# A change to a kernel

A Trainium2 kernel in raw Bass. Each change is traced through the code before it is run; then its result is given, and at the end why.

## The inputs

The reference program's inputs, by name, type and shape:

~~~text
x: float32 [50000, 256]
src: int32 [75000]
dst: int32 [75000]
L0_gnn_W1: float32 [256, 256]
L0_gnn_b1: float32 [256]
L0_gnn_W2: float32 [256, 256]
L0_gnn_b2: float32 [256]
L0_gnn_a: float32 [1]
L1_gnn_W_s: float32 [256, 8, 32]
L1_gnn_b_s: float32 [8, 32]
L1_gnn_W_r: float32 [256, 8, 32]
L1_gnn_b_r: float32 [8, 32]
L1_gnn_a_w: float32 [32]
L1_gnn_a_b: float32 [1]
L2_gnn_W: float32 [256, 128]
L2_gnn_att_src: float32 [4, 32]
L2_gnn_att_dst: float32 [4, 32]
L2_gnn_bias: float32 [128]
L2_gnn_Wp: float32 [128, 256]
L2_gnn_bp: float32 [256]
L3_gnn_W: float32 [256, 256]
L3_gnn_att_src: float32 [4, 64]
L3_gnn_att_dst: float32 [4, 64]
L3_gnn_bias: float32 [256]
~~~

## The kernel

This version passes the check below. Parts that the changes do not touch are left out, as marked.

~~~python
from contextlib import ExitStack
import numpy as np
import concourse.bass as bass
from concourse import mybir
P = 128
TILES = 4
ROWS = TILES * P
F32 = mybir.dt.float32
I32 = mybir.dt.int32
ALU = mybir.AluOpType
ACT = mybir.ActivationFunctionType
AX = mybir.AxisListType
FAR = float(2 ** 20)
# ... lines 14 to 23 stand in the diff
    def __init__(self, nc, ctx):
        self.nc, self.ctx, self.sems, self.base = nc, ctx, {}, {}
    def sem(self, name):
        if name not in self.sems:
            self.sems[name] = self.ctx.enter_context(self.nc.semaphore("s_" + name))
            self.base[name] = 0
        return self.sems[name]
class Phase:
    def __init__(self, flow, n_groups):
        self.flow, self.n, self.queue, self.made = flow, n_groups, {}, {}
        self.lag, self.place = 0, 0
    def at(self, lag, place=0):
        self.lag, self.place = lag, place
# ... lines 37 to 54 stand in the diff
            if q.g - back < 0:
                return
# ... lines 57 to 77 stand in the diff
        items = sorted(items, key=lambda i: (i[0], -i[1]))
        last = max(i[1] for i in items)
        hi = (self.n - 1) // RING * RING
        lo = min(-(-(last + RING) // RING) * RING, hi)
        def static(j):
            for i in items:
                if 0 <= j - i[1] < self.n:
                    self.one(eng, Group((j - i[1]) // RING, (j - i[1]) % RING), i)
        for j in range(lo):
            static(j)
        if hi > lo:
            with eng.Fori(lo // RING, hi // RING) as lap:
                for r in range(RING):
                    for i in items:
                        back, slot = (r - i[1]) // RING, (r - i[1]) % RING
                        self.one(eng, Group(lap + back if back else lap, slot), i)
        for j in range(hi, self.n + last):
            static(j)
    def run(self, nc):
        with nc.Block() as block:
            marks = {"sp": block.sync, "pool": block.gpsimd, "pe": block.tensor, "dve": block.vector, "act": block.scalar}
            for name, mark in marks.items():
                items = self.queue.get(name, [])
                if not items:
# ... lines 102 to 117 stand in the diff
    n, feat = a["x"].shape
    e = a["src"].shape[0]
    links = e - n
    ng = -(-n // ROWS)
    nt = ng * TILES
    last_base = n - ROWS
    kf = feat // P
    V, S, G, T, D = nc.vector, nc.scalar, nc.gpsimd, nc.tensor, nc.sync
    def dram(name, shape, dt=F32):
        return nc.dram_tensor(name, shape, dt, kind="Internal").ap()
    ctx = ExitStack()
    with ctx:
        def sb(name, shape, dt=F32):
            return ctx.enter_context(nc.sbuf_tensor(name, shape, dt))
        flow = Flow(nc, ctx)
# ... lines 133 to 140 left out
        x1 = dram("x1", [n, feat])
        x2 = dram("x2", [n, feat])
# ... lines 143 to 145 left out
        heads1, cols1 = a["L1_gnn_W_s"].shape[1:]
# ... lines 147 to 152 left out
        ident = sb("ident", [P, P])
        iota_row = sb("iota_row", [P, P])
# ... lines 155 to 157 left out
        link_src = sb("link_src", [P, nt], I32)
# ... lines 159 to 174 left out
        w_snd = weight("w_snd", [P, kf, feat], chunks(a["L1_gnn_W_s"].rearrange("d h k -> d (h k)")))
        w_rcv = weight("w_rcv", [P, kf, feat], chunks(a["L1_gnn_W_r"].rearrange("d h k -> d (h k)")))
        w_g2 = weight("w_g2", [P, kf, f2], chunks(a["L2_gnn_W"]))
        w_p2 = weight("w_p2", [P, feat], a["L2_gnn_Wp"])
# ... lines 179 to 184 left out
        a_b = weight("a_b", [P, 1], spread(a["L1_gnn_a_b"], 1))
        b_g2 = weight("b_g2", [P, f2], spread(a["L2_gnn_bias"], f2))
        b_p2 = weight("b_p2", [P, feat], spread(a["L2_gnn_bp"], feat))
# ... lines 188 to 194 left out
        s_w, s_c = flow.sem("weights"), flow.sem("const")
# ... lines 196 to 200 left out
        with ExitStack() as tmp:
            def tb(name, shape, dt=F32):
                return tmp.enter_context(nc.sbuf_tensor(name, shape, dt))
# ... lines 204 to 225 left out
            s_e, s_pad, s_v = flow.sem("edges"), flow.sem("pad"), flow.sem("setup")
            with nc.Block() as block:
# ... lines 228 to 233 left out
                def _(eng):
# ... lines 235 to 254 left out
                def _(eng):
# ... lines 256 to 271 left out
                    eng.iota(iota_i[:, P:P + 1], [[0, 1]], base=0, channel_multiplier=1).then_inc(s_c, 1)
# ... lines 273 to 276 left out
                def _(eng):
# ... lines 278 to 307 left out
            s_cnt = flow.sem("count")
            s_stage, s_sent = flow.sem("stage"), [flow.sem("sent0"), flow.sem("sent1")]
            thr = tb("thr", [P, counts * rounds])
            with nc.Block() as block:
                @block.vector
                def _(eng):
# ... lines 314 to 333 left out
                def _(eng):
                    with eng.Fori(0, rounds) as r:
                        for half in range(2):
                            eng.wait_ge(s_stage, r * 2 + half + 1)
                            eng.sem_inc(flow.sem("passed"), 1)
                            for k in range(STAGE):
                                eng.indirect_dma_start(
                                    out=link_recs, out_offset=bass.IndirectOffsetOnAxis(ap=pos_stage[:, half, k:k + 1], axis=0),
                                    in_=rec_stage[:, half, k, :], in_offset=None,
                                    bounds_check=links - 1, oob_is_err=False).then_inc(s_sent[half], 16)
                    for half in range(2):
                        eng.wait_ge(s_sent[half], rounds * 16 * STAGE)
            s_q, s_got = flow.sem("first"), [flow.sem("got0"), flow.sem("got1")]
            s_back = flow.sem("back")
            pads = P * raw - e
            full_rounds = nt // step_cols
            extra = -(-(nt - full_rounds * step_cols) // STAGE)
            got = tb("got", [P, 2, STAGE, 4])
            with nc.Block() as block:
                @block.tensor
                def _(eng):
                    T.matmul(bank(0, 1)[:, 0:nt], ones[:], below[:, 0:nt], start=True, stop=True).then_inc(s_q, 1)
                @block.vector
                def _(eng):
# ... lines 358 to 365 left out
                    def take(b, half, r):
                        eng.wait_ge(s_got[half], (r + 1) * (16 * STAGE))
                        V.tensor_copy(recs_t[:, bass.ds(b, STAGE), :], got[:, half, :, :]).then_inc(s_back, 1)
# ... lines 369 to 377 left out
                    eng.wait_ge(s_back, 2 * full_rounds + extra)
# ... lines 379 to 388 left out
                    V.tensor_copy(link_src[:], tmp_t[:]).then_inc(s_q, 1)
                @block.gpsimd
                def _(eng):
                    def fetch(half, seq):
                        eng.wait_ge(s_stage, 2 * rounds + seq + 1)
                        eng.sem_inc(flow.sem("passed"), 1)
                        for k in range(STAGE):
                            eng.indirect_dma_start(
                                out=got[:, half, k, :], out_offset=None, in_=link_recs,
                                in_offset=bass.IndirectOffsetOnAxis(ap=pos_stage[:, half, k:k + 1], axis=0),
                                bounds_check=links - 1, oob_is_err=False).then_inc(s_got[half], 16)
# ... lines 400 to 405 left out
                    for half in range(2):
                        eng.wait_ge(s_got[half], (full_rounds + (1 if half < extra else 0)) * 16 * STAGE)
# ... lines 408 to 410 left out
            s_tr, s_tc, s_ts = flow.sem("row_tr"), flow.sem("row_cp"), flow.sem("row_st")
            with nc.Block() as block:
                @block.tensor
                def _(eng):
                    for i in range(2 * nb):
# ... lines 416 to 418 left out
                        T.transpose(bank(0, 1)[0:bt, 0:P], t[:, b * bt:(b + 1) * bt], ident[:]).then_inc(s_tr, 1)
                @block.vector
                def _(eng):
                    for i in range(2 * nb):
                        eng.wait_ge(s_tr, i + 1)
                        eng.wait_ge(s_ts, 16 * i)
                        V.tensor_copy(row_t[0:bt, :], bank(0, 1)[0:bt, 0:P]).then_inc(s_tc, 1)
                @block.sync
                def _(eng):
                    for i in range(2 * nb):
                        d = (slot_dst, slot_open)[i // nb]
                        b = i % nb
                        eng.wait_ge(s_tc, i + 1)
# ... lines 432 to 449 stand in the diff
        t3 = sb("t3", [P, TILES, feat])
        z = sb("z", [P, 2 * TILES, feat])
        zv = sb("zv", [P, 2 * TILES, feat])
        res = sb("res", [P, 2, TILES, feat])
        tab_o = sb("tab_o", [P, 2, TILES * wide])
        stats = sb("stats", [P, TILES, 6])
        moments = sb("moments", [P, TILES, 5])
        var_eps = sb("var_eps", [P, TILES])
# ... lines 458 to 461 left out
        norm_v = sb("norm_v", [P, 3, TILES])
        scanned = sb("scanned", [P, 2, P])
        s_init = flow.sem("init")
        with nc.Block() as block:
            @block.gpsimd
            def _(eng):
                eng.memset(got_rows[:], 0.0).then_inc(s_init, 1)
                eng.memset(scanned[:], 0.0).then_inc(s_init, 1)
                eng.wait_ge(s_init, 2)
        def rows(t, q):
            r0 = min(q.g * ROWS, last_base) if q.static else None
            sl = slice(r0, r0 + ROWS) if q.static else bass.ds(q.g * ROWS, ROWS)
            return t[sl, :].rearrange("(k p) f -> p k f", p=P)
        def tiles(q, k=None):
            c0, m = (q.g * TILES, TILES) if k is None else (q.g * TILES + k, 1)
            return slice(c0, c0 + m) if q.static else bass.ds(c0, m)
# ... lines 478 to 495 stand in the diff
                def tr(q, h=h):
                    for k in range(m):
                        for c in range(chunks_):
                            o = (k * chunks_ + c) * P
                            i = T.transpose(ps[:, o:o + P], src(q)[:, h * m + k, c * P:(c + 1) * P], ident[:])
# ... lines 501 to 512 stand in the diff
                        o = (k * chunks_ + c) * P
                        i = T.matmul(out_, flat[:, o:o + P], w[:, c, :] if chunks_ > 1 else w[:],
                                     start=(c == 0), stop=(c == chunks_ - 1 and extra is None))
                    if extra is not None:
                        i = T.matmul(out_, ident[:], extra(q, k), start=False, stop=True)
                return i
            return mm
        def layer_norm(ph, src, after, dst, dst_free):
            def st(q):
                for k in range(TILES):
                    i = V.bn_stats(stats[:, k, :], src(q)[:, k, :])
                return i
            def halves(q):
                V.tensor_tensor(moments[:, :, 0], stats[:, :, 1], stats[:, :, 4], ALU.add)
                V.tensor_tensor(moments[:, :, 1], stats[:, :, 1], stats[:, :, 4], ALU.subtract)
                return V.tensor_tensor(moments[:, :, 2], stats[:, :, 2], stats[:, :, 5], ALU.add)
            def parts(q):
                V.tensor_scalar(moments[:, :, 3], moments[:, :, 2], 1.0 / feat, EPS, ALU.mult, ALU.add)
                return V.scalar_tensor_tensor(moments[:, :, 4], moments[:, :, 1], 0.25, moments[:, :, 1], ALU.mult, ALU.mult)
            def ln(q):
                for k in range(TILES):
                    i = S.activation(dst(q)[:, k, :], src(q)[:, k, :], ACT.Identity, bias=shift[:, k:k + 1], scale=rstd[:, k:k + 1])
                return i
            ph.step("dve", "stats", after, st)
            ph.step("dve", "halves", [("stats", 0)], halves)
            ph.step("dve", "parts", [("halves", 0)], parts)
            ph.step("dve", "veps", [("parts", 0)], lambda q: V.tensor_tensor(var_eps[:], moments[:, :, 3], moments[:, :, 4], ALU.add))
            ph.step("pool", "rstd", [("veps", 0), ("ln", 1)], lambda q: G.tensor_tensor(rstd[:], var_eps[:], power[:, 0:TILES], ALU.pow))
            ph.step("dve", "shift", [("rstd", 0)], lambda q: V.scalar_tensor_tensor(
                shift[:], moments[:, :, 0], -0.5, rstd[:], ALU.mult, ALU.mult))
            ph.step("act", "ln", [("shift", 0)] + dst_free, ln)
        def grid(ps, width, m=TILES):
            return ps[:, 0:m * width].rearrange("p (k w) -> p k w", k=m)
        def bc(row, width, m=TILES):
            return row[:, 0:width].unsqueeze(1).to_broadcast([P, m, width])
        def hop(table, kind, outs, first=False):
# ... lines 549 to 559 stand in the diff
                for k in range(TILES):
                    o = agg[:, k * feat:(k + 1) * feat]
                    T.matmul(o, sel[:, q.slot, k, :], g[:, k, :], start=True, stop=False)
                    i = T.matmul(o, ident[:], o_rows[:, k, :], start=False, stop=True)
                    if first:
                        i = T.matmul(dn[:, k:k + 1], sel[:, q.slot, k, :], ones[:, 0:1], start=True, stop=True)
                return i
            ph.step("pe", "agg", [("own_t", 0), ("gather", 0), ("sel", 0), ("mean", 1)] + ([("no_link", 1)] if first else []), sum_links)
            if first:
                ph.step("dve", "deg", [("agg", 0)], lambda q: V.tensor_scalar(deg[:], dn[:, 0:TILES], 1.0, None, ALU.add))
                ph.step("dve", "no_link", [("deg", 0)], lambda q: V.tensor_scalar(
                    no_link[:, tiles(q)], dn[:, 0:TILES], 0.5, -BIG, ALU.is_lt, ALU.mult))
                ph.step("dve", "inv", [("deg", 0)], lambda q: V.reciprocal(inv_deg[:, tiles(q)], deg[:]))
            def mean(q):
                for k in range(TILES):
                    i = S.mul(mean_row[:, q.par, k, :], agg[:, k * feat:(k + 1) * feat], inv_deg[:, tiles(q, k)])
                return i
            mean_free = ("st_a", 2) if kind == "hop" else ("up_tr1", 2)
            ph.step("act", "mean", [("agg", 0), mean_free] + ([("inv", 0)] if first else []), mean)
            if kind == "hop":
# ... lines 580 to 592 stand in the diff
            ph.step("act", "neg", [("biased", 0)], lambda q: S.activation(t2[:], t0[:], ACT.Relu, scale=-1.0))
            if kind == "h1":
                ph.step("dve", "prelu", [("neg", 0), ("st_a", 2)], lambda q: V.scalar_tensor_tensor(
                    res[:, q.par], t2[:], neg_slope[:, 0:1], t1[:], ALU.mult, ALU.add))
                ph.dma("act", "st_a", [("prelu", 0)], lambda q: [S.dma_start(rows(outs[0], q), res[:, q.par])])
                ph.run(nc)
# ... lines 599 to 615 stand in the diff
            ph.run(nc)
        small_names = ("maxes", "mx", "d_self", "d_link", "den", "inv", "w_link", "w_self")
# ... lines 618 to 629 stand in the diff
                bank(0, 2), bank(2, 1), bank(3, 1), bank(4, 1), bank(5, 1), bank(6, 1), bank(7, 1))
            if finish == "project":
                agg_ps, o_ps = bank(0, 1), bank(1, 1)
            def field(ps, i):
                return ps[:, P + i * 64:P + i * 64 + hk].rearrange("p (k h) -> p k h", k=TILES)
# ... lines 635 to 666 stand in the diff
            if v2:
                z3 = z[:].rearrange("p k (h c) -> p (k h) c", c=cols)
                ph.step("dve", "z_self", [("own_r", 0), ("own_t", 0), ("z_sum", 1)], lambda q: V.tensor_tensor(
                    z[:, TILES:2 * TILES, :], split(own_t, q.slot, feat), own_r[:, q.par], ALU.add))
                for h in range(2):
                    ph.step("pe", f"spread_r{h}", [("own_r", 0), ("sel_t", 0), ("z_link0", 0) if h else ("z_link1", 1)],
                            each(lambda q: grid(spread_ps, feat, HALF), sel_t, lambda q: own_r[:, q.par], h * HALF, (h + 1) * HALF))
                    ph.step("dve", f"z_link{h}", [(f"spread_r{h}", 0), ("gather", 0)], lambda q, h=h: V.tensor_tensor(
                        z[:, h * HALF:(h + 1) * HALF, :], grid(spread_ps, feat, HALF),
                        split(got_rows, q.slot, feat)[:, h * HALF:(h + 1) * HALF, :], ALU.add))
                ph.step("dve", "leaky", [("z_link1", 0)], lambda q: V.scalar_tensor_tensor(z[:], z[:], 0.01, z[:], ALU.mult, ALU.max))
# ... lines 678 to 706 stand in the diff
            ph.step("pe", "spread_m", [("mx", 0)], each(lambda q: field(max_ps, 2), sel_t, lambda q: tmp["mx"]))
            ph.step("dve", "d_self", [("mx", 0), ("p_self", 1)], lambda q: V.tensor_tensor(tmp["d_self"], ls(q), tmp["mx"], ALU.subtract))
            ph.step("act", "p_self", [("d_self", 0), ("w_self", 2)], lambda q: S.activation(ps_(q), tmp["d_self"], ACT.Exp))
# ... lines 710 to 716 stand in the diff
            ph.step("dve", "den", [("den0", 0)], lambda q: V.tensor_scalar(tmp["den"], tmp["den"], 1e-16 if finish == "project" else 0.0, None, ALU.add))
            ph.step("dve", "inv_d", [("den", 0), ("spread_i", 1)], lambda q: V.reciprocal(tmp["inv"], tmp["den"]))
            ph.step("pe", "spread_i", [("inv_d", 0)], each(lambda q: field(sum_ps, 1), sel_t, lambda q: tmp["inv"]))
            ph.step("dve", "w_self", [("inv_d", 0)], lambda q: V.scalar_tensor_tensor(
                tmp["w_self"], ps_(q), float(loops), tmp["inv"], ALU.mult, ALU.mult))
            ph.step("dve", "w_link", [("spread_i", 0)], lambda q: V.tensor_tensor(tmp["w_link"], pl_(q), field(sum_ps, 1), ALU.mult))
            zl = zv[:, 0:TILES, 0:f]
            zs = zv[:, TILES:2 * TILES, 0:f]
            def heads4(v):
                return v.rearrange("p k (h c) -> p k h c", c=cols)
            ph.step("dve", "v_self", [("w_self", 0), ("agg", 1)], lambda q: V.tensor_tensor(
                heads4(zs), heads4(split(own_t, q.slot, width)[:, :, 0:f]),
                tmp["w_self"].unsqueeze(3).to_broadcast([P, TILES, heads, cols]), ALU.mult))
# ... lines 730 to 765 stand in the diff
            if finish == "x2":
                layer_norm(ph, lambda q: agg_v, [("agg", 0)], lambda q: res[:, q.par], [("st_a", 2), ("t_tr1", 2)])
                ph.dma("act", "st_a", [("ln", 0)], lambda q: [S.dma_start(rows(x2, q), res[:, q.par])])
# ... lines 769 to 782 stand in the diff
                ph.step("dve", "out_b", [("agg", 0), ("relu", 1)], lambda q: V.tensor_tensor(t0[:], agg_v, bc(b_g3, f), ALU.add))
                ph.step("act", "relu", [("out_b", 0), ("x_read", 2)], lambda q: S.activation((t1, t2)[q.par][:], t0[:], ACT.Relu))
                def square(q):
# ... lines 786 to 799 stand in the diff
                ph.dma("act", "st_a", [("ln", 0)], lambda q: [S.dma_start(rows(out, q), res[:, q.par])])
            ph.run(nc)
        hop(a["x"], "hop", [hop_a], first=True)
        hop(hop_a, "h1", [hop_b])
        hop(hop_b, "hop", [hop_a])
        hop(hop_a, "x1", [x1, tab1, recv1])
        gat(x1, tab1, feat, heads1, cols1, 1, "x2", v2=True)
        gat(x2, tab2, w2, heads2, cols2, 2, "project")
# ... lines 808 to 823 left out
~~~

## The check

Each version is built for the chip and then run in the instruction-level simulator with its race detector on. The run must end, and the outputs must be finite and agree with the reference within bounds. A version can fail by a data race, a semaphore race, a deadlock, NaN or inf, wrong values, a read of memory that it has not written, or a refusal by the build. The simulator fills memory that was never written with NaN and refuses most reads of bytes that still belong to an earlier tile.

## Change 1, to the kernel above

~~~diff
--- before.py
+++ after.py
@@ -14,10 +14,10 @@
 BIG = 1.0e30
 EPS = 1e-5
 STAGE = 8
-RING = 4
+RING = 6
 class Group:
     def __init__(self, lap, slot):
-        self.lap, self.slot, self.par = lap, slot, slot % 2
+        self.lap, self.slot, self.tri, self.par = lap, slot, slot % 3, slot % 2
         self.g = RING * lap + slot
         self.static = isinstance(lap, int)
 class Flow:
@@ -37,18 +37,19 @@
     def step(self, engine, name, waits, fn):
         self.flow.sem(name)
         self.put(engine, name, waits, fn, 0)
-    def dma(self, engine, name, waits, fn, count=1):
-        for r in range(RING):
+    def dma(self, engine, name, waits, fn, count=1, depth=2):
+        for r in range(depth):
             self.flow.sem(name + str(r))
-        self.put(engine, name, waits, fn, count)
-    def put(self, engine, name, waits, fn, count):
+        self.put(engine, name, waits, fn, (count, depth))
+    def put(self, engine, name, waits, fn, made):
         assert name not in self.made
-        self.made[name] = count
-        self.queue.setdefault(engine, []).append((self.place, self.lag, name, waits, fn, count))
+        self.made[name] = made
+        self.queue.setdefault(engine, []).append((self.place, self.lag, name, waits, fn, made))
         self.place += 1
-    def landed(self, name, lap, slot, count):
-        s = name + str(slot)
-        return self.flow.sem(s), self.flow.base[s] + (lap + 1) * (16 * count)
+    def landed(self, name, lap, slot):
+        count, depth = self.made[name]
+        s = name + str(slot % depth)
+        return self.flow.sem(s), lap * (RING // depth * 16 * count) + ((slot // depth + 1) * 16 * count + self.flow.base[s])
     def wait(self, eng, q, producer, back):
         k = self.made[producer]
         if q.static and not 0 <= q.g - back < self.n:
@@ -57,21 +58,21 @@
             back = q.g - (self.n - 1)
         if k:
             lap, slot = (q.slot - back) // RING, (q.slot - back) % RING
-            sem, count = self.landed(producer, q.lap + lap if lap else q.lap, slot, k)
+            sem, count = self.landed(producer, q.lap + lap if lap else q.lap, slot)
         else:
             sem, count = self.flow.sem(producer), q.g + (1 - back + self.flow.base[producer])
         eng.wait_ge(sem, count)
     def one(self, eng, q, item):
-        _, _, name, waits, fn, count = item
+        _, _, name, waits, fn, made = item
         for producer, back in waits:
             self.wait(eng, q, producer, back)
         if waits and name == "gather":
             eng.sem_inc(self.flow.sem("passed"), 1)
-        if count and name.startswith("st_") and q.static and q.g == self.n - 1:
+        if made and name.startswith("st_") and q.static and q.g == self.n - 1:
             self.wait(eng, q, name, 1)
-        if count:
+        if made:
             for d in fn(q):
-                d.then_inc(self.flow.sem(name + str(q.slot)), 16)
+                d.then_inc(self.flow.sem(name + str(q.slot % made[1])), 16)
         else:
             fn(q).then_inc(self.flow.sem(name), 1)
     def sweep(self, eng, items):
@@ -102,16 +103,16 @@
                     continue
                 def body(eng, items=items):
                     self.sweep(eng, items)
-                    for _, _, label, _, _, count in items:
-                        if count:
-                            for r in range(RING):
-                                lap = (self.n - 1 - r) // RING
-                                eng.wait_ge(*self.landed(label, lap, r, count))
+                    for _, _, label, _, _, made in items:
+                        if made:
+                            for g in range(self.n - made[1], self.n):
+                                eng.wait_ge(*self.landed(label, g // RING, g % RING))
                 mark(body)
-        for name, count in self.made.items():
-            if count:
-                for r in range(RING):
-                    self.flow.base[name + str(r)] += ((self.n - 1 - r) // RING + 1) * 16 * count
+        for name, made in self.made.items():
+            if made:
+                count, depth = made
+                for r in range(depth):
+                    self.flow.base[name + str(r)] += ((self.n - 1 - r) // depth + 1) * 16 * count
             else:
                 self.flow.base[name] += self.n
 def build_program(nc, a, out):
@@ -432,18 +433,17 @@
                         eng.dma_start(d[b * bt:(b + 1) * bt, :], row_t[0:bt, :]).then_inc(s_ts, 16)
                     eng.wait_ge(s_ts, 16 * 2 * nb)
         wide = max(feat, w2, w3)
-        own_x = sb("own_x", [P, RING, TILES, feat])
+        own_x = sb("own_x", [P, 3, TILES, feat])
         own_t = sb("own_t", [P, RING, TILES * wide])
         got_rows = sb("got_rows", [P, RING, TILES * wide])
         idx = sb("idx", [P, RING, TILES], I32)
         sel = sb("sel", [P, RING, TILES, P])
-        sel_end = sb("sel_end", [P, RING, TILES, P])
+        sel_end = sb("sel_end", [P, 3, TILES, P])
         sel_t = sb("sel_t", [P, RING, TILES, P])
         own_r = sb("own_r", [P, 2, TILES, feat])
         dst_rows = sb("dst_rows", [P, 2, TILES * P])
         opens = sb("opens", [TILES * heads1, 2, P])
-        xt = sb("xt", [P, TILES, kf, P])
-        xt_b = sb("xt_b", [P, TILES, kf, P])
+        xt = sb("xt", [P, 2, TILES * feat])
         t0 = sb("t0", [P, TILES, feat])
         t1 = sb("t1", [P, TILES, feat])
         t2 = sb("t2", [P, TILES, feat])
@@ -478,18 +478,17 @@
         def split(t, par, width):
             return t[:, par, 0:TILES * width].rearrange("p (k w) -> p k w", k=TILES)
         HALF = TILES // 2
-        def fetch_links(ph, table, width, done):
+        def fetch_links(ph, table, width, done, sel_done):
             ph.at(0)
-            ph.step("dve", "idx", [("gather", 4)], lambda q: V.tensor_copy(idx[:, q.slot, :], link_src[:, tiles(q)]))
-            ph.dma("pool", "gather", [("idx", 0), (done, 4)], lambda q: [
+            ph.step("dve", "idx", [("gather", 6)], lambda q: V.tensor_copy(idx[:, q.slot, :], link_src[:, tiles(q)]))
+            ph.dma("pool", "gather", [("idx", 0), (done, 6)], lambda q: [
                 G.indirect_dma_start(out=got_rows[:, q.slot, k * width:(k + 1) * width], out_offset=None, in_=table,
                                      in_offset=bass.IndirectOffsetOnAxis(ap=idx[:, q.slot, k:k + 1], axis=0),
-                                     bounds_check=n - 1, oob_is_err=False) for k in range(TILES)], count=TILES)
-            ph.step("dve", "sel", [(done, 4)], lambda q: V.tensor_tensor(
+                                     bounds_check=n - 1, oob_is_err=False) for k in range(TILES)], count=TILES, depth=RING)
+            ph.step("dve", "sel", [(sel_done, 6)], lambda q: V.tensor_tensor(
                 sel[:, q.slot], iota_row[:].unsqueeze(1).to_broadcast([P, TILES, P]),
                 link_dst[:, tiles(q)].unsqueeze(2).to_broadcast([P, TILES, P]), ALU.is_equal))
         def transpose_rows(ph, name, src, to, ps, after, ps_free, to_free, chunks_=kf):
-            flat = to[:].rearrange("p k c f -> p (k c f)")
             parts = 2 if chunks_ > 1 else 1
             m = TILES // parts
             for h in range(parts):
@@ -501,12 +500,12 @@
                     return i
                 def cp(q, h=h):
                     w = m * chunks_ * P
-                    return S.copy(flat[:, h * w:(h + 1) * w], ps[:, 0:w])
+                    return S.copy(to(q)[:, h * w:(h + 1) * w], ps[:, 0:w])
                 ph.step("pe", f"{name}_tr{h}", after + (ps_free if h == 0 else [(f"{name}_xt0", 0)]), tr)
                 ph.step("act", f"{name}_xt{h}", [(f"{name}_tr{h}", 0)] + (to_free if h == 0 else []), cp)
         def product(frm, w, width, ps, k0, k1, chunks_=kf, extra=None):
-            flat = frm[:].rearrange("p k c f -> p (k c f)")
             def mm(q):
+                flat = frm(q)
                 for k in range(k0, k1):
                     out_ = ps[:, (k - k0) * width:(k - k0 + 1) * width]
                     for c in range(chunks_):
@@ -549,11 +548,11 @@
             ph = Phase(flow, ng)
             agg, tp, dn, dn2 = bank(0, 2), bank(2, 1), bank(4, 2), bank(6, 2)
             mean_row = own_r
-            ph.dma("sp", "own_t", [("agg", 4)], lambda q: [D.dma_start(split(own_t, q.slot, feat), rows(table, q))])
+            ph.dma("sp", "own_t", [("agg", 6)], lambda q: [D.dma_start(split(own_t, q.slot, feat), rows(table, q))], depth=RING)
             if kind == "x1":
-                ph.at(1)
-                ph.dma("sp", "own_x", [("add_x", 4)], lambda q: [D.dma_start(own_x[:, q.slot], rows(a["x"], q))])
-            fetch_links(ph, table, feat, "agg")
+                ph.at(2)
+                ph.dma("sp", "own_x", [("add_x", 3)], lambda q: [D.dma_start(own_x[:, q.tri], rows(a["x"], q))], depth=3)
+            fetch_links(ph, table, feat, "agg", "agg")
             ph.at(1)
             def sum_links(q):
                 g, o_rows = split(got_rows, q.slot, feat), split(own_t, q.slot, feat)
@@ -580,13 +579,16 @@
                 ph.dma("act", "st_a", [("mean", 0)], lambda q: [S.dma_start(rows(outs[0], q), mean_row[:, q.par])])
                 ph.run(nc)
                 return
+            xt_of = lambda q: xt[:, q.par]
             w, b = (w_l0a, b_l0a) if kind == "h1" else (w_l0b, b_l0b)
             ph.at(2)
-            transpose_rows(ph, "up", lambda q: mean_row[:, q.par], xt, tp, [("mean", 0)], [("up_xt1", 1)], [("up_mm", 1)])
-            ph.step("pe", "up_mm", [("up_xt1", 0), ("pre_b" if kind == "x1" else "biased", 1)], product(xt, w, feat, dn, 0, TILES))
+            transpose_rows(ph, "up", lambda q: mean_row[:, q.par], xt_of, tp, [("mean", 0)], [("up_xt1", 1)], [("up_mm", 2)])
+            ph.at(3)
+            ph.step("pe", "up_mm", [("up_xt1", 0), ("pre_b" if kind == "x1" else "biased", 1)], product(xt_of, w, feat, dn, 0, TILES))
             if kind == "x1":
                 ph.step("dve", "pre_b", [("up_mm", 0), ("neg", 1)], lambda q: V.tensor_tensor(t0[:], grid(dn, feat), bc(b, feat), ALU.add))
-                ph.step("dve", "biased", [("pre_b", 0), ("own_x", 0)], lambda q: V.tensor_tensor(t0[:], t0[:], own_x[:, q.slot], ALU.add))
+                ph.step("dve", "biased", [("pre_b", 0), ("own_x", 0)], lambda q: V.tensor_tensor(t0[:], t0[:], own_x[:, q.tri], ALU.add))
+                ph.at(4)
             else:
                 ph.step("dve", "biased", [("up_mm", 0), ("neg", 1)], lambda q: V.tensor_tensor(t0[:], grid(dn, feat), bc(b, feat), ALU.add))
             ph.step("act", "pos", [("biased", 0), ("prelu", 1)], lambda q: S.activation(t1[:], t0[:], ACT.Relu))
@@ -599,17 +601,18 @@
                 return
             ph.step("dve", "prelu", [("neg", 0), ("ln", 1)], lambda q: V.scalar_tensor_tensor(
                 t3[:], t2[:], neg_slope[:, 0:1], t1[:], ALU.mult, ALU.add))
-            ph.at(3)
-            ph.step("dve", "add_x", [("prelu", 0)], lambda q: V.tensor_tensor(t3[:], t3[:], own_x[:, q.slot], ALU.add))
+            ph.step("dve", "add_x", [("prelu", 0)], lambda q: V.tensor_tensor(t3[:], t3[:], own_x[:, q.tri], ALU.add))
             layer_norm(ph, lambda q: t3, [("add_x", 0)], lambda q: res[:, q.par], [("st_a", 2), ("x1_tr1", 2)])
             ph.dma("act", "st_a", [("ln", 0)], lambda q: [S.dma_start(rows(outs[0], q), res[:, q.par])])
-            ph.at(4)
+            ph.at(5)
+            zt = lambda q: z[:, q.par * TILES:(q.par + 1) * TILES, :].rearrange("p k f -> p (k f)")
             tp2 = bank(3, 1)
-            transpose_rows(ph, "x1", lambda q: res[:, q.par], xt_b, tp2, [("ln", 0)], [("x1_xt1", 1)], [("rcv_mm", 1)])
-            ph.step("pe", "snd_mm", [("x1_xt1", 0), ("rcv", 1)], product(xt_b, w_snd, feat, dn2, 0, TILES))
+            transpose_rows(ph, "x1", lambda q: res[:, q.par], zt, tp2, [("ln", 0)], [("x1_xt1", 1)], [("rcv_mm", 2)])
+            ph.at(6)
+            ph.step("pe", "snd_mm", [("x1_xt1", 0), ("rcv", 1)], product(zt, w_snd, feat, dn2, 0, TILES))
             ph.step("dve", "snd", [("snd_mm", 0), ("st_s", 2)], lambda q: V.tensor_tensor(split(tab_o, q.par, feat), grid(dn2, feat), bc(b_snd, feat), ALU.add))
             ph.dma("act", "st_s", [("snd", 0)], lambda q: [S.dma_start(rows(outs[1], q), split(tab_o, q.par, feat))])
-            ph.step("pe", "rcv_mm", [("snd", 0)], product(xt_b, w_rcv, feat, dn2, 0, TILES))
+            ph.step("pe", "rcv_mm", [("snd", 0)], product(zt, w_rcv, feat, dn2, 0, TILES))
             ph.step("dve", "rcv", [("rcv_mm", 0), ("st_r", 2)], lambda q: V.tensor_tensor(
                 zv[:, q.par * TILES:(q.par + 1) * TILES, :], grid(dn2, feat), bc(b_rcv, feat), ALU.add))
             ph.dma("act", "st_r", [("rcv", 0)], lambda q: [S.dma_start(rows(outs[2], q), zv[:, q.par * TILES:(q.par + 1) * TILES, :])])
@@ -618,12 +621,12 @@
         gat_small = {k: sb("g_" + k, [P, TILES, heads1]) for k in small_names}
         p_self = sb("p_self", [P, 2, TILES, heads1])
         p_link = sb("p_link", [P, 2, TILES, heads1])
-        logits = sb("logits", [P, 2, 2 * TILES, heads1])
+        logits = sb("logits", [P, 3, 2 * TILES, heads1])
         flat_logits = {h: sb(f"flat_logits{h}", [P, TILES * h]) for h in {heads1, heads2, heads3}}
         def gat(xin, table, width, heads, cols, loops, finish, v2=False):
             ph = Phase(flow, ng)
-            TA = 5 if finish == "project" else 4
-            x_done = {"x2": "agg", "project": "o_mm1", "out": "x_read"}[finish]
+            TA = 8 if finish == "project" else 6
+            x_done, x_lag = {"x2": ("agg", 5), "project": ("o_mm1", 6), "out": ("x_read", 6)}[finish]
             f = heads * cols
             hk = TILES * heads
             agg_ps, spread_ps, sum_ps, tp, dn, log_ps, max_ps = (
@@ -635,32 +638,34 @@
             tmp = {k: v[:, :, 0:heads] for k, v in gat_small.items()}
             ps_ = lambda q: p_self[:, q.par, :, 0:heads]
             pl_ = lambda q: p_link[:, q.par, :, 0:heads]
-            le = lambda q: logits[:, q.par, 0:TILES, 0:heads]
-            ls = lambda q: logits[:, q.par, TILES:2 * TILES, 0:heads]
+            le = lambda q: logits[:, q.tri, 0:TILES, 0:heads]
+            ls = lambda q: logits[:, q.tri, TILES:2 * TILES, 0:heads]
             lflat = flat_logits[heads]
             def slot_rows(t, q):
                 c0 = q.g * TILES
                 return t[slice(c0, c0 + TILES) if q.static else bass.ds(c0, TILES), :]
             ph.at(0)
-            ph.dma("sp", "own_t", [("v_self", 4)], lambda q: [D.dma_start(split(own_t, q.slot, width), rows(table, q))])
+            ph.dma("sp", "own_t", [("v_self", 6)], lambda q: [D.dma_start(split(own_t, q.slot, width), rows(table, q))], depth=RING)
             if v2:
                 ph.dma("sp", "own_r", [("z_self", 2), ("spread_r1", 2)], lambda q: [D.dma_start(own_r[:, q.par], rows(recv1, q))])
             ph.dma("sp", "dst_row", [("sel_t", 2)], lambda q: [D.dma_start(
                 dst_rows[:, q.par, :], slot_rows(slot_dst, q).rearrange("(o k) s -> o (k s)", o=1).to_broadcast([P, TILES * P]))])
+            ph.at(1)
             ph.dma("sp", "open_row", [("scan", 2)], lambda q: [D.dma_start(
                 opens[k * heads:(k + 1) * heads, q.par, :], slot_rows(slot_open, q)[k:k + 1, :].to_broadcast([heads, P])) for k in range(TILES)], count=TILES)
-            ph.at(1)
-            ph.dma("sp", "own_x", [(x_done, 4)], lambda q: [D.dma_start(own_x[:, q.slot], rows(xin, q))])
-            fetch_links(ph, table, width, "agg")
-            ph.step("dve", "sel_t", [("dst_row", 0), ("agg", 4)], lambda q: V.tensor_scalar(
+            ph.at(x_lag - 2)
+            ph.dma("sp", "own_x", [(x_done, 3)], lambda q: [D.dma_start(own_x[:, q.tri], rows(xin, q))], depth=3)
+            fetch_links(ph, table, width, "v_link", "agg")
+            ph.step("dve", "sel_t", [("dst_row", 0), ("agg", 6)], lambda q: V.tensor_scalar(
                 sel_t[:, q.slot].rearrange("p k s -> p (k s)"), dst_rows[:, q.par, :], iota_col[:, 0:1], None, ALU.is_equal))
-            ph.step("dve", "sel_end", [("agg", 4)], lambda q: V.tensor_tensor(
-                sel_end[:, q.slot], iota_row[:].unsqueeze(1).to_broadcast([P, TILES, P]),
+            ph.step("dve", "sel_end", [("seg_max", 3)], lambda q: V.tensor_tensor(
+                sel_end[:, q.tri], iota_row[:].unsqueeze(1).to_broadcast([P, TILES, P]),
                 link_end[:, tiles(q)].unsqueeze(2).to_broadcast([P, TILES, P]), ALU.is_equal))
             def each(out, lhs, rhs, k0=0, k1=TILES):
                 def go(q):
+                    at = q.tri if lhs is sel_end else q.slot
                     for k in range(k0, k1):
-                        i = T.matmul(out(q)[:, k - k0, :], lhs[:, q.slot, k, :], rhs(q)[:, k, :], start=True, stop=True)
+                        i = T.matmul(out(q)[:, k - k0, :], lhs[:, at, k, :], rhs(q)[:, k, :], start=True, stop=True)
                     return i
                 return go
             ph.at(1)
@@ -678,29 +683,32 @@
                 ph.step("dve", "z_w", [("leaky", 0)], lambda q: V.tensor_tensor(
                     z3, z3, a_w[:].unsqueeze(1).to_broadcast([P, 2 * TILES * heads, cols]), ALU.mult))
                 ph.step("dve", "z_sum", [("z_w", 0)], lambda q: V.tensor_reduce(
-                    logits[:, q.par].rearrange("p k h -> p (k h)"), z3, AX.X, ALU.add))
+                    logits[:, q.tri].rearrange("p k h -> p (k h)"), z3, AX.X, ALU.add))
+                ph.at(2)
                 ph.step("dve", "logit", [("z_sum", 0)], lambda q: V.tensor_scalar(
-                    logits[:, q.par], logits[:, q.par], a_b[:, 0:1], None, ALU.add))
+                    logits[:, q.tri], logits[:, q.tri], a_b[:, 0:1], None, ALU.add))
             else:
-                ph.step("pe", "spread_a", [("own_t", 0), ("sel_t", 0), ("scan", 1)] + ([] if finish == "out" else [("t_a", TA)]), each(
+                ph.step("pe", "spread_a", [("own_t", 0), ("sel_t", 0), ("s_back", 2)] + ([] if finish == "out" else [("t_a", TA)]), each(
                     lambda q: field(log_ps, 0), sel_t, lambda q: split(own_t, q.slot, width)[:, :, f + heads:f + 2 * heads]))
                 ph.step("dve", "z_self", [("own_t", 0)], lambda q: V.tensor_tensor(
                     ls(q), split(own_t, q.slot, width)[:, :, f:f + heads], split(own_t, q.slot, width)[:, :, f + heads:f + 2 * heads], ALU.add))
                 ph.step("dve", "z_link", [("spread_a", 0), ("gather", 0)], lambda q: V.tensor_tensor(
                     le(q), field(log_ps, 0), split(got_rows, q.slot, width)[:, :, f:f + heads], ALU.add))
-                lg = lambda q: logits[:, q.par, :, 0:heads]
+                lg = lambda q: logits[:, q.tri, :, 0:heads]
                 ph.step("dve", "logit", [("z_link", 0), ("z_self", 0)], lambda q: V.scalar_tensor_tensor(
                     lg(q), lg(q), 0.2, lg(q), ALU.mult, ALU.max))
+                ph.at(2, 1)
             ph.step("dve", "l_flat", [("logit", 0), ("l_tr", 1)], lambda q: V.tensor_copy(lflat[:].rearrange("p (k h) -> p k h", k=TILES), le(q)))
-            ph.step("pe", "l_tr", [("l_flat", 0), ("scan", 1)] + ([("t_a", TA)] if v2 else []), lambda q: T.transpose(log_ps[0:hk, 0:P], lflat[:], ident[:]))
+            ph.step("pe", "l_tr", [("l_flat", 0), ("s_back", 1)] + ([("t_a", TA - 1)] if v2 else [("z_link", -1)]), lambda q: T.transpose(log_ps[0:hk, 0:P], lflat[:], ident[:]))
             ph.step("dve", "scan", [("l_tr", 0), ("open_row", 0), ("s_tr", 2)], lambda q: V.tensor_tensor_scan(
                 scanned[0:hk, q.par, :], opens[0:hk, q.par, :], log_ps[0:hk, 0:P], -BIG, ALU.add, ALU.max))
+            ph.step("pe", "s_tr", [("scan", 0)], lambda q: T.matmul(
+                log_ps[:, 384:384 + hk], scanned[:, q.par, :], ident[:, 0:hk], start=True, stop=True))
+            ph.step("act", "s_back", [("s_tr", 0), ("seg_max", 1)], lambda q: S.copy(
+                tmp["maxes"], log_ps[:, 384:384 + hk].rearrange("p (k h) -> p k h", k=TILES)))
             log_done = ph.place
-            ph.at(2)
-            ph.step("pe", "s_tr", [("scan", 0), ("d_link0", 1)], lambda q: T.matmul(
-                field(max_ps, 0).rearrange("p k h -> p (k h)"), scanned[:, q.par, :], ident[:, 0:hk], start=True, stop=True))
-            ph.step("act", "s_back", [("s_tr", 0), ("seg_max", 1)], lambda q: S.copy(tmp["maxes"], field(max_ps, 0)))
-            ph.step("pe", "seg_max", [("s_back", 0), ("sel_end", 0)], each(lambda q: field(max_ps, 1), sel_end, lambda q: tmp["maxes"]))
+            ph.at(3)
+            ph.step("pe", "seg_max", [("s_back", 0), ("sel_end", 0), ("d_link0", 1)], each(lambda q: field(max_ps, 1), sel_end, lambda q: tmp["maxes"]))
             ph.step("dve", "mx0", [("seg_max", 0), ("spread_m", 1)], lambda q: V.tensor_tensor(
                 tmp["mx"], field(max_ps, 1), no_link[:, tiles(q)].unsqueeze(2).to_broadcast([P, TILES, heads]), ALU.add))
             ph.step("dve", "mx", [("mx0", 0)], lambda q: V.tensor_tensor(tmp["mx"], tmp["mx"], ls(q), ALU.max))
@@ -710,7 +718,7 @@
             ph.step("dve", "d_link0", [("spread_m", 0), ("p_link", 1)], lambda q: V.tensor_tensor(tmp["d_link"], le(q), field(max_ps, 2), ALU.subtract))
             ph.step("dve", "d_link", [("d_link0", 0)], lambda q: V.tensor_scalar(tmp["d_link"], tmp["d_link"], 0.0, None, ALU.min))
             ph.step("act", "p_link", [("d_link", 0), ("w_link", 2), ("sum_p", 2)], lambda q: S.activation(pl_(q), tmp["d_link"], ACT.Exp))
-            ph.at(3)
+            ph.at(4)
             ph.step("pe", "sum_p", [("p_link", 0), ("w_link", 1)], each(lambda q: field(sum_ps, 0), sel, pl_))
             ph.step("dve", "den0", [("sum_p", 0), ("p_self", 0)], lambda q: V.scalar_tensor_tensor(
                 tmp["den"], ps_(q), float(loops), field(sum_ps, 0), ALU.mult, ALU.add))
@@ -730,36 +738,38 @@
             ph.step("dve", "v_link", [("w_link", 0), ("agg", 1)], lambda q: V.tensor_tensor(
                 heads4(zl), heads4(split(got_rows, q.slot, width)[:, :, 0:f]),
                 tmp["w_link"].unsqueeze(3).to_broadcast([P, TILES, heads, cols]), ALU.mult))
+            ph.at(5)
             def agg(q):
                 for k in range(TILES):
                     o = agg_ps[:, k * f:(k + 1) * f]
                     T.matmul(o, sel[:, q.slot, k, :], zl[:, k, :], start=True, stop=False)
                     i = T.matmul(o, ident[:], zs[:, k, :], start=False, stop=not v2)
                     if v2:
-                        i = T.matmul(o, ident[:], own_x[:, q.slot, k, :], start=False, stop=True)
+                        i = T.matmul(o, ident[:], own_x[:, q.tri, k, :], start=False, stop=True)
                 return i
             ph.step("pe", "agg", [("v_self", 0), ("v_link", 0)] + ([("own_x", 0), ("ln", 1)] if v2 else [("out_b", 1)]), agg)
             agg_v = grid(agg_ps, f)
             def table_out(nxt_w, nxt_wa, nf, nheads, nwidth, dst, xsrc):
                 ph.at(TA)
                 o = lambda q: split(tab_o, q.par, nwidth)
-                transpose_rows(ph, "t", xsrc, xt, tp, [("ln", 0)], [("t_xt1", 1)], [("t_mm", 1)])
+                x_t = lambda q: xt[:, 0]
+                transpose_rows(ph, "t", xsrc, x_t, tp, [("ln", 0)], [("t_xt1", 1)], [("t_mm", 1)])
                 parts = TILES * nf // 512
                 m = TILES // parts
                 for h in range(parts):
                     ph.step("pe", f"t_mm{h}", [("t_xt1", 0), (f"t_h{h - 1}", 0) if h else (f"t_h{parts - 1}", 1)],
-                            product(xt, nxt_w, nf, dn, h * m, (h + 1) * m))
+                            product(x_t, nxt_w, nf, dn, h * m, (h + 1) * m))
                     ph.step("act", f"t_h{h}", [(f"t_mm{h}", 0), ("st_t", 2)], lambda q, h=h: S.copy(
                         o(q)[:, h * m:(h + 1) * m, 0:nf], grid(dn, nf, m)))
                 att = log_ps[:, 0:TILES * 2 * nheads]
                 def mm(q):
                     for k in range(TILES):
                         for c in range(kf):
-                            i = T.matmul(att[:, k * 2 * nheads:(k + 1) * 2 * nheads], xt[:, k, c, :],
+                            i = T.matmul(att[:, k * 2 * nheads:(k + 1) * 2 * nheads], xt[:, 0, (k * kf + c) * P:(k * kf + c + 1) * P],
                                          nxt_wa[:, c].rearrange("p j h -> p (j h)"), start=(c == 0), stop=(c == kf - 1))
                     return i
                 ph.place = max(ph.place, log_done)
-                ph.step("pe", "t_mm", [("t_xt1", 0), ("scan", 1 - TA)], mm)
+                ph.step("pe", "t_mm", [("t_xt1", 0), ("s_back", 2 - TA)], mm)
                 ph.step("act", "t_a", [("t_mm", 0), ("st_t", 2)], lambda q: S.copy(
                     o(q)[:, :, nf:nwidth], att.rearrange("p (k w) -> p k w", k=TILES)))
                 ph.dma("act", "st_t", [(f"t_h{parts - 1}", 0), ("t_a", 0)], lambda q: [S.dma_start(rows(dst, q), o(q))])
@@ -769,14 +779,17 @@
                 table_out(w_g2, w_a2, f2, heads2, w2, tab2, lambda q: res[:, q.par])
             elif finish == "project":
                 ph.step("dve", "out_b", [("agg", 0), ("o_tr0", 1)], lambda q: V.tensor_tensor(t0[:, :, 0:f], agg_v, bc(b_g2, f), ALU.add))
-                ph.at(4)
-                transpose_rows(ph, "o", lambda q: t0, xt_b, o_ps, [("out_b", 0)], [("o_xt0", 1)], [("o_mm1", 1)], chunks_=1)
+                ph.at(6)
+                o_t = lambda q: xt[:, 1]
+                t13 = lambda q: (t1, t3)[q.par]
+                transpose_rows(ph, "o", lambda q: t0, o_t, o_ps, [("out_b", 0)], [("o_xt0", 1)], [("o_mm1", 1)], chunks_=1)
                 for h in range(2):
                     ph.step("pe", f"o_mm{h}", [("o_xt0", 0), ("own_x", 0), ("out0", 0) if h else ("out1", 1)],
-                            product(xt_b, w_p2, feat, spread_ps, h * HALF, (h + 1) * HALF, chunks_=1, extra=lambda q, k: own_x[:, q.slot, k, :]))
-                    ph.step("dve", f"out{h}", [(f"o_mm{h}", 0), ("ln", 1)], lambda q, h=h: V.tensor_tensor(
-                        t3[:, h * HALF:(h + 1) * HALF, :], grid(spread_ps, feat, HALF), bc(b_p2, feat, HALF), ALU.add))
-                layer_norm(ph, lambda q: t3, [("out1", 0)], lambda q: res[:, q.par], [("st_a", 2), ("t_tr1", 2)])
+                            product(o_t, w_p2, feat, spread_ps, h * HALF, (h + 1) * HALF, chunks_=1, extra=lambda q, k: own_x[:, q.tri, k, :]))
+                    ph.step("dve", f"out{h}", [(f"o_mm{h}", 0), ("ln", 2)], lambda q, h=h: V.tensor_tensor(
+                        t13(q)[:, h * HALF:(h + 1) * HALF, :], grid(spread_ps, feat, HALF), bc(b_p2, feat, HALF), ALU.add))
+                ph.at(7)
+                layer_norm(ph, t13, [("out1", 0)], lambda q: res[:, q.par], [("st_a", 2), ("t_tr1", 2)])
                 ph.dma("act", "st_a", [("ln", 0)], lambda q: [S.dma_start(rows(x3, q), res[:, q.par])])
                 table_out(w_g3, w_a3, f3, heads3, w3, tab3, lambda q: res[:, q.par])
             else:
@@ -786,14 +799,14 @@
                     for k in range(TILES):
                         i = S.activation(z[:, k, :], (t1, t2)[q.par][:, k, :], ACT.Square, accum_out=sq[:, k:k + 1])
                     return i
-                ph.at(4)
+                ph.at(6)
                 ph.step("act", "sq", [("relu", 0), ("norm", 1)], square)
                 ph.step("pool", "norm", [("sq", 0), ("norm_c", 1)], lambda q: G.tensor_tensor(norm_v[:, 0, :], sq[:], power[:, TILES:2 * TILES], ALU.pow))
                 ph.step("dve", "norm_c", [("norm", 0)], lambda q: V.tensor_scalar(norm_v[:, 1, :], norm_v[:, 0, :], 1e-12, None, ALU.max))
                 ph.step("dve", "inv_n", [("norm_c", 0)], lambda q: V.reciprocal(norm_v[:, 2, :], norm_v[:, 1, :]))
                 def add_x(q):
                     for k in range(TILES):
-                        i = V.scalar_tensor_tensor(t3[:, k, :], (t1, t2)[q.par][:, k, :], norm_v[:, 2, k:k + 1], own_x[:, q.slot, k, :], ALU.mult, ALU.add)
+                        i = V.scalar_tensor_tensor(t3[:, k, :], (t1, t2)[q.par][:, k, :], norm_v[:, 2, k:k + 1], own_x[:, q.tri, k, :], ALU.mult, ALU.add)
                     return i
                 ph.step("dve", "x_read", [("inv_n", 0), ("own_x", 0), ("ln", 1)], add_x)
                 layer_norm(ph, lambda q: t3, [("x_read", 0)], lambda q: res[:, q.par], [("st_a", 2)])
~~~

### Trace

**Step 1. The hunks in order.**
- `RING = 6` and `Group.tri = slot % 3`.
- `dma` gets `depth`; `landed`, `one`, the final waits and `base` count per `slot % depth`.
- Buffers: `own_x` and `sel_end` 3 deep; `own_t`, `got_rows`, `idx`, `sel`, `sel_t` follow RING; `xt` becomes `[P, 2, TILES * feat]`; `xt_b` is gone.
- `fetch_links`: distances 6, separate `sel_done`; `to` and `frm` become functions of q.
- hop: lags spread to 6, `xt` by parity, `z` halves as second transpose target.
- gat: `logits` 3 deep, `TA` 6 or 8, `s_tr` moves into `log_ps[:, 384:384 + hk]`, new waits on `s_back` and `z_link`.
- project: `xt[:, 0]` and `xt[:, 1]`, `t13`; out: lag 6.

**Step 2. Semaphore arithmetic.** `landed` gives `lap * (RING // depth * 16 * count) + ((slot // depth + 1) * 16 * count + base)`. For depth 2, group 0 is 16, group 2 is 32, group 4 is 48, and group 6 (lap 1, slot 0) is 48 + 16 = 64. Depth 3: group 3 is 32, group 6 is 32 + 16 = 48. Depth 6: group 6 is 32. The base adds `(n-1-r)//depth + 1` uses, which matches. Every name keeps one depth in all phases (`own_t` 6, `own_x` 3, `gather` 6, `st_a` 2). Counts agree.

**Step 3. Can two DMAs in flight share a semaphore?** The Trainium skill's DMA page warns that one semaphore over two flying transfers can be met by the later one's increments. `own_r` g waits `z_self` g-2, which waited for `own_r` g-2. `dst_row` goes through `sel_t` 2, `open_row` through `scan` 2. `own_x` g waits `add_x`, `agg`, `o_mm1` or `x_read` of g-3, each behind `own_x` g-3. Stores: `mean`, `prelu`, `ln`, `snd`, `rcv`, `t_h` each wait for the store two groups back. `gather` g waits `v_link` or `agg` g-6, which is behind gather g-6. No overlap between groups on one semaphore. The last group's overlapping store still waits on its predecessor through `self.wait(eng, q, name, 1)`.

**Step 4. Order of a queue.** A queue runs by trip j, then `(place, -lag)`. A wait is harmless if the producer's trip g - back + lag is earlier, or the same with an earlier key. Static trips run to `lo`; for last = 8, lo = 18, so dynamic groups start at 10 and the back of 6 stays nonnegative; `spread_a` back 8 has g of at least 17.

**Step 5. hop x1.** `own_x` (lag 2) waits `add_x` g-3 at trip g+1. `up_xt0` waits `up_mm` g-2 at g+1, before g+2. `pre_b` (key 1,-3) waits `neg` g-1, trip g+3, the same trip, key (1,-4): earlier. That also protects `t0`, since `pos` precedes `neg` on ScalarE, which is strict FIFO. `ln` waits `x1_tr1` g-2 at g+3, before g+4. `x1_xt0` waits `rcv_mm` g-2 at g+4, before g+5; `z` halves alternate by parity, TILES * feat values each, and nothing else in this phase uses `z`. `snd_mm` reads all of the half after `x1_xt1`. PSUM banks 0-1, 2, 3, 4-5, 6-7 stay disjoint. h1 has the same form.

**Step 6. gat buffers.** `logits[tri]`: g is written at trip g+1 (`z_sum` or `z_self`), last readers of g-3 are `mx`, `d_self`, `d_link0` at trip g, all VectorE, earlier in its queue and covered by its own wait on `d_link0` in `d_link`. `sel_end` g waits `seg_max` g-3, same trip g, place 0 against place 4. `got_rows` last reader is `v_link`; `agg` reads `zv`, so the relaxed `done` holds. `sel` and `sel_t` wait `agg` g-6 at trip g-1; `spread_*` and `sum_p` precede that agg. `v_self` and `v_link` (4, places 7, 8) wait `agg` g-1, trip g+4, place 0. `maxes`: `s_back` (place 5) waits `seg_max` g-1 in the same trip, place 0. `p_self` and `p_link` wait `w_self`, `w_link`, `sum_p` two back at trip g+2, before g+3.

**Step 7. Bank 6 in the v2 phase.** `l_tr` g waits `s_back` g-1 and `t_a` g-5 (trip g+1). `scan` reads, `s_tr` waits `scan`, `s_back` reads columns 384 on. `t_mm` of g-4 in that trip waits `s_back` of g (2 - TA = -4), place 5 against at least 6. The next `l_tr` waits both. At the end the index clamps to n-1. Every other-engine access is ordered. Columns: hk is at most 64, so 384 + hk fits 512.

**Step 8. Bank 6 in project and out.** `l_tr` g adds `("z_link", -1)`: z_link g+1 runs at the same trip g+2 with key (2,-1), after `l_tr`'s (2,-2). Is it a cycle? `z_link` needs `spread_a` g+1, key (0,-1) on TensorE, ahead of `l_tr`, and a gather. VectorE work ahead of `z_link` in that trip has place at most 2, for instance `l_flat` g, which wants `l_tr` g-1. `scan` g is place 3. Nothing needs `l_tr` g, so no cycle. For n-1 the wait clamps to `z_link` n-1.

`spread_a` g+1 waits `s_back` g-1 and `t_a` g-7 (trip g+1). The last `l_tr`, n-1 at trip n+1, has no `spread_a` in its trip, so who orders it after `t_a` n-8 at trip n? TensorE first runs `t_tr1` n-7, key (2,-8), which waits `t_xt0` n-7; that ScalarE copy follows `t_a` n-8 in a strict FIFO. Closed by `[(f"{name}_xt0", 0)]`. `t_mm` waits `s_back` at +6, trip equal, place 5 before 8.

**Step 9. max_ps and sum_ps.** `seg_max` g waits `d_link0` g-1, the last reader of field 2; `spread_m` follows `mx`, after `mx0` read field 1. Field 0 has no user left. `sum_p` waits `w_link` g-1. Both banks alternate cleanly.

**Step 10. project and out tails.** `out_b` g (5, place 1) waits `o_tr0` g-1, trip g+5, place 0. `o_xt0` waits `o_mm1` g-1. `xt[:, 1]` is apart from `xt[:, 0]`, which `t_xt0` refills after `t_mm` g-1. `out{h}` waits `ln` g-2, trip g+5, before g+6; `t13` alternates t1 and t3, unused otherwise here. `ln` (7) waits `t_tr1` g-2 at g+6. In out, `relu` g waits `x_read` g-2 at g+4, and `z` is only scratch of `sq`.

**Step 11. Space and first reads.** With feat 256 (each half of 2 tiles fills a bank), growth is near 19 KiB per partition: about 8.25 each for `own_t` and `got_rows`, 4 each for `sel` and `sel_t`, less 4 and 2. Visible large buffers come to roughly 163 KiB, with weights on top, against 208 KiB; left-out lines prevent an exact sum. `got_rows` and `scanned` are memset whole; each third of `logits` is written before `logit` reads it. DMA semaphores fall in number.

**Step 12. Weighing.** No unordered access or backward cycle was found. The riskiest new access is `l_tr` into bank 6 in the project phase, closed by `("z_link", -1)`, `spread_a`'s `t_a` wait and, at the tail, `t_tr1`. Remaining doubt lies in SBUF space and left-out lines. The forecast is a pass.

Verdict before the run: it passes the check (chance of passing: 86 in 100).

### Result

The version passed the check.

## Why change 1 passed

A near version deadlocked:

~~~text
DeadlockException: Deadlock detected!
simulate(): machine quiescent with 23 timeline(s) still parked — deadlock:
  Core 0: PE waits for ACT, ACT waits for PE.
  The program has branches, so an instruction said to be still to come may never run.
  Core 0: PE is stuck at I-15444 (Matmult, kernel.py:668): s_s_back (Sem193) is 98 and must be >= 99. ACT I-20482 (TensorCopy, kernel.py:707) would add 1, but ACT is stuck at it; 45 more instructions would add to it.
[cut]
~~~

From that version to this one:

~~~diff
--- before.py
+++ after.py
@@ -689,5 +689,5 @@
                     logits[:, q.tri], logits[:, q.tri], a_b[:, 0:1], None, ALU.add))
             else:
-                ph.step("pe", "spread_a", [("own_t", 0), ("sel_t", 0), ("s_back", 1)] + ([] if finish == "out" else [("t_a", TA)]), each(
+                ph.step("pe", "spread_a", [("own_t", 0), ("sel_t", 0), ("s_back", 2)] + ([] if finish == "out" else [("t_a", TA)]), each(
                     lambda q: field(log_ps, 0), sel_t, lambda q: split(own_t, q.slot, width)[:, :, f + heads:f + 2 * heads]))
                 ph.step("dve", "z_self", [("own_t", 0)], lambda q: V.tensor_tensor(
~~~

The near version broke at the reuse of `log_ps` in the two later attention phases. `spread_a` has lag 1 and place 0. `l_tr`, `s_tr` and `s_back` have lag 2 and places 2, 4 and 5.

In the trip that runs `spread_a` for group g, the queue behind it holds `l_tr` and `s_tr` for g-1. The passing line waits on `("s_back", 2)`, so on group g-2, whose copy belongs to the trip before.

The near version waited on `("s_back", 1)`, and its message fits that line. PE stops at a Matmult because `s_s_back` is 98 and must be 99, and ACT is stuck at the TensorCopy that would add 1. That copy, likely `s_back`, waits for `s_tr`, which sits behind the stopped matmul on PE. A target of 99 over a count of 98 fits group 1 with a base of 98, likely in the "project" phase, since the v2 phase has no `spread_a`.

Dropping to distance 2 leaves the bank guarded: `l_tr` waits `("z_link", -1)`, so TensorE does not write the bank while `z_link` still reads it, although their columns differ (0 to 127 against 128 on). The rule that an in-order queue cannot wait for work behind itself follows from the code's sweep order and the message.

On a chip. No chip run of this version is shown, and a pass in the simulator leaves that open.

The trace in hindsight. The forecast was right. Step 8 decided it: "`spread_a` g+1 waits `s_back` g-1", a group finished in trip g+1, together with the place and lag keys around `z_link`.

Step 8 has one false phrase: "Nothing needs `l_tr` g". `scan` g waits on it through `("l_tr", 0)`, and `l_flat` g+1 through `("l_tr", 1)`. What holds is narrower: no VectorE item ahead of `z_link` g+1 needs it. The conclusion stands.

Step 11's total of about 163 KiB covered the visible large buffers only; weights and left-out buffers came on top, which left the space in doubt. The result settles that doubt for this build, where everything fitted, and it bore out the absence of a cycle in the simulator.

To carry over. When a software pipeline is restaged, place each wait's producer by trip and queue position, with everything it depends on. A wait whose chain returns to the same engine later in the same trip deadlocks.
